# Regrouping the key-feature accumulation steps into pairs in the per-unit stage schedule

A Trainium2 kernel in raw Bass, reviewed for correctness before it was run.

## The reference

~~~python
import numpy as np
import jax
import jax.numpy as jnp
def _softmax(x, axis=-1):
    return jax.nn.softmax(x, axis=axis)
def _gelu(x):
    return jax.nn.gelu(x, approximate=True)
def _silu(x):
    return jax.nn.silu(x)
def _sigmoid(x):
    return jax.nn.sigmoid(x)
def _layernorm(x, axis=-1, eps=1e-05):
    m = jnp.mean(x, axis=axis, keepdims=True)
    v = jnp.var(x, axis=axis, keepdims=True)
    return (x - m) / jnp.sqrt(v + eps)
def _scatter_add(tgt, idx, src, axis=0):
    return tgt.at[idx].add(src)
def _segment_sum(src, seg, n):
    return jax.ops.segment_sum(src, seg, n)
kernel_name = 'mk_seq_postln_d1_jaxref_r2_db3043'
def setup_inputs(seed: int=0):
    np.random.seed(seed)
    _w = jnp.asarray
    def _L0_attn_setup():
        import jax, jax.numpy as jnp
        import numpy as np
        import math
        D_MODEL = 512
        NHEAD = 16
        M = 128
        D_K = D_MODEL // NHEAD
        EPS = 1e-06
        def create_orf(key, d_k, m):
            k1, k2 = jax.random.split(key)
            n_blocks = math.ceil(m / d_k)
            blocks = jax.random.normal(k1, (n_blocks, d_k, d_k), dtype=jnp.float32)
            q, _ = jnp.linalg.qr(blocks)
            scale = jnp.linalg.norm(jax.random.normal(k2, (m, d_k), dtype=jnp.float32), axis=1)
            return scale[:, None] * q.reshape(-1, d_k)[:m]
        def feature_map(x, orf):
            m, d_k = orf.shape
            proj = x @ orf.T / d_k ** 0.25
            norm = jnp.sum(x * x, axis=-1, keepdims=True) / (2.0 * math.sqrt(d_k))
            return (jnp.exp(proj - norm) + EPS) / math.sqrt(m)
        key = jax.random.key(seed)
        ks = jax.random.split(key, 10)
        s = 1.0 / math.sqrt(D_MODEL)
        inp = {'x': jax.random.normal(ks[0], (4, 2048, D_MODEL), dtype=jnp.float32)}
        names = ['q', 'k', 'v', 'o']
        for i, n in enumerate(names):
            inp[f'W{n}'] = jax.random.uniform(ks[1 + 2 * i], (D_MODEL, D_MODEL), dtype=jnp.float32, minval=-s, maxval=s)
            inp[f'b{n}'] = jax.random.uniform(ks[2 + 2 * i], (D_MODEL,), dtype=jnp.float32, minval=-s, maxval=s)
        inp['orf'] = create_orf(ks[9], D_K, M)
        return inp
    _L0_attn_in = _L0_attn_setup()
    def _L0_ffn_setup():
        import jax, jax.numpy as jnp
        import numpy as np
        EPS = 1e-05
        @jax.custom_vjp
        def ste_quantize(w):
            scale = jnp.maximum(jnp.mean(jnp.abs(w)), EPS)
            return jnp.clip(jnp.round(w / scale), -1.0, 1.0)
        def _ste_fwd(w):
            return (ste_quantize(w), None)
        def _ste_bwd(_, g):
            return (g,)
        ste_quantize.defvjp(_ste_fwd, _ste_bwd)
        key = jax.random.key(seed)
        k1, k2 = jax.random.split(key)
        x = jax.random.normal(k1, (8, 4096, 512), dtype=jnp.float32)
        weight = jax.random.normal(k2, (512, 512), dtype=jnp.float32) * 0.02
        return {'x': x, 'weight': weight}
    _L0_ffn_in = _L0_ffn_setup()
    _d = {'L0_attn_x': _L0_attn_in['x'], 'L0_attn_Wq': _L0_attn_in['Wq'], 'L0_attn_bq': _L0_attn_in['bq'], 'L0_attn_Wk': _L0_attn_in['Wk'], 'L0_attn_bk': _L0_attn_in['bk'], 'L0_attn_Wv': _L0_attn_in['Wv'], 'L0_attn_bv': _L0_attn_in['bv'], 'L0_attn_Wo': _L0_attn_in['Wo'], 'L0_attn_bo': _L0_attn_in['bo'], 'L0_attn_orf': _L0_attn_in['orf'], 'L0_ffn_weight': _L0_ffn_in['weight']}
    _x0 = _d['L0_attn_x']
    _d['L0_attn_x'] = jax.random.normal(jax.random.fold_in(jax.random.key(seed), 1), (8, 1024, 512), dtype=_x0.dtype)
    del _x0
    return _d
def reference(L0_attn_x, L0_attn_Wq, L0_attn_bq, L0_attn_Wk, L0_attn_bk, L0_attn_Wv, L0_attn_bv, L0_attn_Wo, L0_attn_bo, L0_attn_orf, L0_ffn_weight):
    def _L0_attn_ref(x, Wq, bq, Wk, bk, Wv, bv, Wo, bo, orf):
        import jax, jax.numpy as jnp
        import numpy as np
        import math
        D_MODEL = 512
        NHEAD = 16
        M = 128
        D_K = D_MODEL // NHEAD
        EPS = 1e-06
        def create_orf(key, d_k, m):
            k1, k2 = jax.random.split(key)
            n_blocks = math.ceil(m / d_k)
            blocks = jax.random.normal(k1, (n_blocks, d_k, d_k), dtype=jnp.float32)
            q, _ = jnp.linalg.qr(blocks)
            scale = jnp.linalg.norm(jax.random.normal(k2, (m, d_k), dtype=jnp.float32), axis=1)
            return scale[:, None] * q.reshape(-1, d_k)[:m]
        def feature_map(x, orf):
            m, d_k = orf.shape
            proj = x @ orf.T / d_k ** 0.25
            norm = jnp.sum(x * x, axis=-1, keepdims=True) / (2.0 * math.sqrt(d_k))
            return (jnp.exp(proj - norm) + EPS) / math.sqrt(m)
        B, L, D = x.shape
        H, dh = (NHEAD, D // NHEAD)
        def split(y):
            return y.reshape(B, L, H, dh).transpose(0, 2, 1, 3).reshape(B * H, L, dh)
        q = feature_map(split(x @ Wq.T + bq), orf)
        k = feature_map(split(x @ Wk.T + bk), orf)
        v = split(x @ Wv.T + bv)
        kv = jnp.einsum('nlm,nld->nmd', k, v)
        ksum = jnp.sum(k, axis=1)
        buf = jnp.concatenate([kv, ksum[..., None]], axis=-1)
        out = jnp.einsum('nlm,nmd->nld', q, buf)
        out = out[..., :-1] / out[..., -1:]
        out = out.reshape(B, H, L, dh).transpose(0, 2, 1, 3).reshape(B, L, D)
        return out @ Wo.T + bo
    def _L0_ffn_ref(x, weight):
        import jax, jax.numpy as jnp
        import numpy as np
        EPS = 1e-05
        @jax.custom_vjp
        def ste_quantize(w):
            scale = jnp.maximum(jnp.mean(jnp.abs(w)), EPS)
            return jnp.clip(jnp.round(w / scale), -1.0, 1.0)
        def _ste_fwd(w):
            return (ste_quantize(w), None)
        def _ste_bwd(_, g):
            return (g,)
        ste_quantize.defvjp(_ste_fwd, _ste_bwd)
        w_ternary = ste_quantize(weight)
        scale = jnp.maximum(jnp.mean(jnp.abs(weight)), EPS)
        return jnp.einsum('bsi,oi->bso', x, w_ternary * scale)
    x = L0_attn_x
    x = _layernorm(x + _L0_attn_ref(x, L0_attn_Wq, L0_attn_bq, L0_attn_Wk, L0_attn_bk, L0_attn_Wv, L0_attn_bv, L0_attn_Wo, L0_attn_bo, L0_attn_orf), axis=-1)
    x = _layernorm(x + _L0_ffn_ref(x, L0_ffn_weight), axis=-1)
    return x
_drawn_inputs = setup_inputs
def setup_inputs(seed=0):
    import zlib
    import numpy as np
    out = dict(_drawn_inputs(seed))
    spreads = {}
    factors = {}
    for name, (base, spread) in spreads.items():
        noise = np.random.default_rng([zlib.crc32(name.encode()), seed]).standard_normal(out[name].shape)
        drawn = base * np.exp(spread * noise) if base else spread * noise
        out[name] = jnp.asarray(drawn.astype(out[name].dtype))
    for name, factor in factors.items():
        out[name] = (out[name] * factor).astype(out[name].dtype)
    return out
~~~

## The kernel before

This version passed the check below.

Parts that the change does not touch are left out, as marked.

~~~python
import math
from contextlib import ExitStack
import concourse.bass as bass
from concourse import mybir
F32, F32R = mybir.dt.float32, mybir.dt.float32r
ACT, ALU = mybir.ActivationFunctionType, mybir.AluOpType
B, L, D, H, DH, M = 8, 1024, 512, 16, 32, 128
P = 128
KT = D // P
TT = L // P
HG = 4
NG = H // HG
NU = 2 * NG
HALF = L // 2
EPS, LN_EPS, W_EPS = 1e-6, 1e-5, 1e-5
C_EXP = DH ** -0.25
A_SQ = math.sqrt(1.0 / (2.0 * math.sqrt(DH)) / C_EXP)
NR = 2 * HG
QK = 3 * DH + NR
KK = 2 * DH + NR
def is_key(u):
    return u % 2 == 0
def unit_stages(u, more):
    g = u // 2
    def f(*tiles):
        return [("F", u, n) for n in tiles]
    def also(*stages):
        return list(stages) if more else []
    def xt(*tiles):
        return also(*[("XT", t) for t in tiles])
    if u < NU - 2:
        p = [[("P", u + 2, h, part)] for h in range(2) for part in range(2)]
        s0, s1, l0, l1 = ([(kind, u + 2, h)] for kind in "SL" for h in range(2))
    elif is_key(u):
        p, s0, s1, l0, l1 = [[], [], xt(2), xt(4)], [], [], xt(3), []
    else:
        p = [xt(5), xt(6), also(("P", 0, 0, 0), ("P", 0, 0, 1)), also(("P", 0, 1, 0), ("P", 0, 1, 1))]
        s0, s1, l0, l1 = (also((kind, 0, h)) for kind in "SL" for h in range(2))
    if is_key(u):
        seq = f(0, 1) + p[0] + ([("N", 1)] if u == 0 else []) + p[1] + [("G", g, 0)]
        between = {1: s0, 3: p[2], 6: p[3]}
        for r in range(1, 7):
            seq += (l0 if r == 6 else []) + f(r + 1) + between.get(r, []) + [("G", g, r)]
        return seq + s1 + l1
    seq = f(0, 1) + [("G", g, 7)] + p[0] + ([("N", u + 1)] if u + 1 < NU else []) + f(2, 3) + [("KVT", g)]
    seq += p[1] + ([("R", g - 1, 1, 1)] if u == NU - 1 else [])
    if u < NU - 1:
        seq += s0 + [("GG", g, 0), ("R", g, 0)] + f(4, 5) + p[2] + f(6, 7) + p[3] + l0 + s1 + l1
        return seq + [("GG", g, 1), ("N", u + 2)] + (xt(0, 1) + [("R", g, 1, 0)] if u + 2 == NU - 1 else [("R", g, 1)])
    seq += [("GG", g, 0)] + xt(7) + [("R", g, 0)] + f(4, 5) + p[2] + f(6, 7) + s0 + [("A", 0), ("A", 1)]
    return seq + p[3][:1] + [("GG", g, 1)] + l0 + p[3][1:] + s1 + l1
def output_stages(more):
    def also(*stages):
        return list(stages) if more else []
    seq = [("O", 0), ("LN", 0), ("A", 2), ("R", NG - 1, 1, 0), ("O", 1), ("LN", 1), ("Y", 0), ("A", 3)]
    seq += [("O", 2), ("YT", 0), ("LN", 2), ("Y", 1)] + also(("V", 0)) + [("R", NG - 1, 1, 1), ("FF", 0)]
    seq += also(("N", 0)) + [("YT", 1)]
    for t in range(3, TT):
        seq += ([("A", t + 1)] if t + 1 < TT else []) + [("O", t), ("LN", t), ("Y", t - 1), ("ST", t - 3)]
        seq += [("FF", t - 2)] + also(("V", t - 2)) + [("YT", t - 1)]
    seq += also(("V", TT - 2)) + [("ST", TT - 3), ("FF", TT - 2), ("Y", TT - 1)] + also(("P", 1, 0, 0))
    seq += [("YT", TT - 1)]
    seq += also(("P", 1, 0, 1), ("S", 1, 0), ("L", 1, 0)) + [("FF", TT - 1)]
    seq += also(("V", TT - 1)) + [("ST", TT - 2)]
    return seq + also(("P", 1, 1, 0), ("P", 1, 1, 1), ("S", 1, 1), ("L", 1, 1)) + [("ST", TT - 1)]
def projected(u, h):
    return [("P", u, h, 0), ("P", u, h, 1), ("S", u, h), ("L", u, h)]
PROLOGUE = [("XT", t) for t in range(6)] + [("V", 0), ("XT", 6), ("XT", 7)]
PROLOGUE += projected(0, 0) + projected(0, 1) + [("V", 1), ("N", 0)]
PROLOGUE += [("V", t) for t in range(2, 5)] + projected(1, 0) + [("V", 5)] + projected(1, 1) + [("V", 6), ("V", 7)]
BODY = [s for u in range(NU) for s in unit_stages(u, True)] + output_stages(True)
LAST = [s for u in range(NU) for s in unit_stages(u, False)] + output_stages(False)
RING = {"V": "pj", "P": "pj", "O": "pj", "FF": "pj", "XT": "pj", "F": "ft", "YT": "ft", "N": "nb"}
RING_SIZE = {"pj": 2, "ft": 2, "nb": 1}
def bank_uses(seq, before):
    uses = {ring: list(before[ring]) for ring in RING_SIZE}
    out = []
    for n, stage in enumerate(seq):
        ring = RING.get(stage[0])
        if stage[0] in ("S", "L", "LN"):
            source = ("O", stage[1]) if stage[0] == "LN" else ("P", *stage[1:], 0)
            out.append((next(bank for s, (bank, _) in zip(seq, out) if s == source), None))
            continue
        if ring is None:
            out.append((None, None))
            continue
        size = RING_SIZE[ring]
        mine = uses[ring]
        if stage[0] == "P" and stage[3]:
            out.append((out[mine[-1][0]][0], None))
            continue
        old = mine[-size] if len(mine) >= size else None
        out.append(((len(mine) - len(before[ring])) % size, old))
        mine.append((n, stage))
    return out
def tail(seq):
    out = {}
    for ring, size in RING_SIZE.items():
        mine = [(None, s) for s in seq if RING.get(s[0]) == ring and not (s[0] == "P" and s[3])]
        out[ring] = mine[-size:]
    return out
def attention_kernel(nc, x, Wq, bq, Wk, bk, Wv, bv, Wo, bo, orf, wff, out):
    x_tiles = x.rearrange("b (t p) d -> b t p d", p=P)
    out_tiles = out.rearrange("b (t p) d -> b t p d", p=P)
    ctx = ExitStack()
    with ctx:
        def sb(name, shape, dt=F32):
            return ctx.enter_context(nc.sbuf_tensor(name, shape, dt))
        def sem(name):
            return ctx.enter_context(nc.semaphore(name))
        WH = {w: sb(f"W{w}_hi", [P, KT, D], F32R) for w in "qkvo"}
        WL = {w: sb(f"W{w}_lo", [P, KT, D], F32R) for w in "qkvo"}
        WT3 = sb("W_ternary", [P, KT, D], F32R)
        XH, XL = sb("x_hi", [P, KT, L], F32R), sb("x_lo", [P, KT, L], F32R)
        VA = sb("values_then_attention", [P, TT, D])
        ST = sb("stacks", [P, 2, 4 * L], F32R)
        EH, EL = sb("unit_hi", [P, 2, L], F32R), sb("unit_lo", [P, L], F32R)
        SQ = sb("squares_then_x", [P, L])
        FE = sb("features", [P, 4, HG, M + 1])
        XR = sb("rows", [P, 4, D])
        BO = sb("out_bias", [P, D])
        ident = sb("ident", [P, P])
        WQS = sb("orf_query", [P, HG, M], F32R)
        MA = sb("orf_key_a", [P, 2 * M], F32R)
        MB = sb("orf_key_b", [P, 2, 2 * M], F32R)
        NP_ = sb("norm_columns", [P, DH])
        ones = sb("ones", [P, P])
        KVS = sb("kv_ksum", [P, NG, 2 * P])
        KVT = sb("kv_ksum_t", [P, 2 * P])
        NH, NN = sb("norm_hi", [P, 2 * P], F32R), sb("norm_rows", [P, 2 * P], F32R)
        DR = sb("den", [P, 2, HALF])
        cols = sb("cols", [P, 128])
        def col(a, n=1):
            return cols[:, a:a + n]
        BC, ABC, BVC = col(0, NU), col(NU, NU), col(2 * NU, KT)
        NEGM, EPSL, EXPO, EV = col(20), col(21), col(22), col(23)
        WSUM, SC, HS, NHS = col(24), col(25), col(26), col(27)
        RSUM, CC = col(28, 2 * NG), col(36, 2 * NG)
        stats = sb("stats", [P, 2, 4, 12])
        def ln(kind, t, a, n=1):
            return stats[:, kind, t % 4, a:a + n]
        PS = [ctx.enter_context(nc.psum_tensor(f"ps{i}", [P, 512], F32)) for i in range(8)]
        BANKS = {"pj": PS[0:2], "ft": PS[2:4], "nb": PS[4:5]}
        ND, DN = PS[5:7], PS[7]
        class Signal:
            def __init__(self, name, per, credit=0, step=1):
                self.sem, self.per, self.credit, self.step = sem(name), per, credit, step
            def nth(self, batch, k):
                return batch[0] * (self.per * self.step) + (self.credit + k + batch[1] * self.per) * self.step
        t_xt, t_v, t_p = Signal("xt_done", TT), Signal("v_done", TT), Signal("p_done", 2 * NU)
        t_n, t_kvt = Signal("n_done", NU, 1), Signal("kvt_done", NG, 1)
        t_f, t_g, t_gg = Signal("f_done", 8 * NU, 9), Signal("g_done", 8 * NG), Signal("gg_done", 2 * NG, 1)
        t_o, t_yt, t_ff = Signal("o_done", TT), Signal("yt_done", TT), Signal("ff_done", TT, 1)
        a_xhi, a_v, a_p = Signal("x_hi_ready", TT), Signal("v_ready", TT), Signal("unit_hi_sq_ready", 4 * NU)
        a_exp, a_kc = Signal("features_ready", 8 * NU), Signal("kv_copied", 3 * NG)
        a_den, a_ahi = Signal("den_copied", 2 * NG, 1), Signal("a_hi_ready", TT)
        a_y, a_yhi, a_out = Signal("y_ready", TT), Signal("y_hi_ready", TT), Signal("out_ready", TT)
        v_xlo, v_plo, v_n = Signal("x_lo_ready", TT), Signal("unit_lo_ready", 2 * NU), Signal("norms_ready", 2 * NU)
        v_ks = Signal("features_added", 7 * NG)
        v_kvc, v_c = Signal("kv_ready", NG), Signal("eps_sums_ready", NG)
        v_rc, v_a = Signal("reciprocal_ready", 2 * NG, 0, 2), Signal("attention_ready", 2 * NG, 2, 2)
        v_alo, v_ylo = Signal("a_lo_ready", TT, TT), Signal("y_lo_ready", TT, 2)
        v_ln = [Signal("ln1_steps", 5 * TT, 1), Signal("ln2_steps", 5 * TT, 4)]
        g_xb = Signal("x_plus_bias_ready", TT)
        g_ln = [Signal("ln1_scale_ready", 2 * TT), Signal("ln2_scale_ready", 2 * TT)]
        d_xl = [Signal(f"x_loaded{t}", 1, 0, 16) for t in range(TT)]
        d_xr = [Signal(f"rows_loaded{t}", 1, 0, 16) for t in range(TT)]
        d_st = [Signal(f"rows_stored{s}", TT // 4, 1, 16) for s in range(4)]
        KEY_LIFTS, QUERY_LIFTS = 10, 12
        lifted = [Signal("keys_lifted", NG * KEY_LIFTS, 1, 16), Signal("queries_lifted", NG * QUERY_LIFTS, 1, 16)]
        n_lifted = [Signal("norms_lifted_even", 4 * (NG - 1), 0, 16), Signal("norms_lifted_odd", 4 * NG, 0, 16)]
        n_first = Signal("norms_lifted_first", 4, 0, 16)
        def lifts(u):
            return (KEY_LIFTS if is_key(u) else QUERY_LIFTS) * (u // 2 + 1)
        def unit_lifted(eng, j, u):
            if u < 0:
                eng.wait_ge(lifted[u % 2].sem, lifted[u % 2].nth(j, 0))
            else:
                eng.wait_ge(lifted[u % 2].sem, lifted[u % 2].nth(j, lifts(u)))
        def norms_lifted(eng, j, u):
            if u < 0:
                if j[1]:
                    eng.wait_ge(n_lifted[1].sem, n_lifted[1].nth(j, 0))
            elif u == 0:
                eng.wait_ge(n_first.sem, n_first.nth(j, 4))
            else:
                eng.wait_ge(n_lifted[u % 2].sem, n_lifted[u % 2].nth(j, 4 * ((u + 1) // 2)))
        def lift_norms(queue, wait, sig, j, u):
            slot = ST[:, u % 2, :].bitcast(F32)
            wait(v_n.sem, v_n.nth(j, 2 * u + 2))
            for c in range(4):
                src = NN[DH * c:DH * c + NR, :].bitcast(F32).unsqueeze(1)
                if is_key(u):
                    dst = slot[2 * DH:2 * DH + NR, 2 * L:4 * L].rearrange("p (a t) -> p a t", a=2)
                    n = 2
                else:
                    dst = slot[3 * DH:3 * DH + NR, :].rearrange("p (a t) -> p a t", a=HG)
                    n = HG
                queue.dma_start(dst[:, :, 256 * c:256 * (c + 1)], src.broadcast_to([NR, n, 256])).then_inc(sig.sem, 16)
        s_ld, s_k, s_pe, s_act, s_dve, s_pool = (sem(n) for n in (
            "setup_loaded", "setup_consts", "setup_pe", "setup_act", "setup_dve", "setup_pool"))
        s_wlo, s_chain, s_bv = sem("setup_w_lo"), sem("setup_chain"), sem("setup_bv")
        s_go, s_pin = sem("setup_finished"), sem("carries_a_wait")
        s_ld2 = [sem(f"setup_w{n}") for n in range(5)]
        WS = [VA[:, 4 * n:4 * n + 4, :] for n in range(2)]
        sources = [Wq, Wk, Wv, Wo, wff]
        orf_rep = DR[:, 1, 0:P]
        bv_rep = DR[:, 0, :]
        lo_rows = FE[:, 1, 0, 0:4 * HG]
        def x_stage(t):
            return XR[:, t, :] if t < 4 else SQ[:, D * (t % 2):D * (t % 2 + 1)]
        def x_rows(t):
            return XR[:, t, :].rearrange("p (a m) -> p a m", a=HG) if t < 4 else FE[:, t - 4, :, 0:M]
        def old_bank(stage, j):
            kind, k = stage[0], stage[1]
            if kind == "V":
                return a_v, a_v.nth(j, k + 1)
            if kind == "P":
                return v_plo, v_plo.nth(j, 2 * k + stage[2] + 1)
            if kind == "O":
                return v_ln[0], v_ln[0].nth(j, 5 * k + 1)
            if kind == "FF":
                return v_ln[1], v_ln[1].nth(j, 5 * k + 1)
            if kind == "F":
                return a_exp, a_exp.nth(j, 8 * k + stage[2] + 1)
            if kind == "XT":
                return v_xlo, v_xlo.nth(j, k + 1)
            if kind == "YT":
                return v_ylo, v_ylo.nth(j, k + 1)
            return v_n, v_n.nth(j, 2 * k + 2)
        def looks_ahead(stage):
            return stage[0] in ("XT", "V") or stage[:2] == ("N", 0) or (stage[0] in "PSL" and stage[1] < 2)
        none = {ring: [] for ring in RING_SIZE}
        BANKING = {id(PROLOGUE): bank_uses(PROLOGUE, none), id(BODY): bank_uses(BODY, tail(BODY)),
                   id(LAST): bank_uses(LAST, tail(BODY))}
        def steps(seq, j):
            for n, (stage, (bank, old)) in enumerate(zip(seq, BANKING[id(seq)])):
                mine = (j, 1) if seq is BODY and looks_ahead(stage) else (j, 0)
                if old is not None:
                    m, prev = old
                    if m is None:
                        old = (prev, (j, 0 if looks_ahead(prev) else -1))
                    else:
                        old = (prev, (j, 1 if seq is BODY and looks_ahead(prev) else 0))
                yield stage, mine, (None if bank is None else BANKS[RING.get(stage[0], "pj")][bank]), old
        def batches(eng, program):
            program(PROLOGUE, 0)
# ... lines 248 to 252 left out
        def _(sp):
# ... lines 254 to 279 left out
            def program(seq, i):
# ... lines 281 to 283 left out
                for stage, j, _, _ in steps(seq, i):
# ... lines 285 to 311 left out
                    elif kind == "N" and u == 0:
                        lift_norms(sp, wait, n_first, j, 0)
                    elif kind == "N" and u == NU - 2 and seq is BODY:
                        for t in range(4):
                            wait(d_st[t].sem, d_st[t].nth(j, 0))
                            load_x((i, 1), t)
                    elif kind == "XT" and u == 4 and seq is BODY or kind == "N" and u == NU - 1 and seq is LAST:
                        for t in range(4):
                            load_rows((i, 0), t, seq is BODY)
            batches(sp, program)
        @block.gpsimd
        def _(pool):
# ... lines 324 to 367 left out
            def program(seq, i):
# ... lines 369 to 371 left out
                for stage, j, _, _ in steps(seq, i):
# ... lines 373 to 376 left out
                    elif kind == "N" and t > 0:
                        if t == NU - 1 and seq is BODY:
                            wait(t_n.sem, t_n.nth(j, NU))
                            load_x((i, 1), 4)
                            load_x((i, 1), 5)
# ... lines 382 to 393 left out
        def _(act):
# ... lines 395 to 407 left out
            def program(seq, i):
                for stage, j, ps, _ in steps(seq, i):
# ... lines 410 to 443 left out
                    elif kind == "G" and stage[2] == 7:
# ... lines 445 to 448 left out
                        act.wait_ge(a_kc.sem, a_kc.nth(j, 3 * u + 1))
                        nc.scalar.activation(KVT[:, 0:M], kv[:, 0:M], ACT.Identity, bias=EV,
                                             accum_out=RSUM[:, 2 * u:2 * u + 1]).then_inc(a_kc.sem, 1)
                        nc.scalar.activation(KVT[:, M:2 * M], kv[:, 2 * M:3 * M], ACT.Identity, bias=EPSL,
                                             accum_out=RSUM[:, 2 * u + 1:2 * u + 2]).then_inc(a_kc.sem, 1)
                    elif kind == "GG":
# ... lines 455 to 472 left out
            def split_hi(j, t):
                act.wait_ge(v_a.sem, v_a.nth(j, 7 if t < 4 else 8))
                if t < 2:
                    act.wait_ge(t_f.sem, t_f.nth(j, 8 * NU))
                else:
                    act.wait_ge(t_o.sem, t_o.nth(j, t - 1))
# ... lines 479 to 488 left out
        def _(dve):
# ... lines 490 to 573 left out
            def program(seq, i):
                for stage, j, ps, _ in steps(seq, i):
# ... lines 576 to 589 left out
                    elif kind == "N":
# ... lines 591 to 594 left out
                        nc.vector.scalar_tensor_tensor(out=NN[:, :], in0=NH[:, :].bitcast(F32), scalar=NEGM,
                                                       in1=ps[:, 0:256], op0=ALU.mult, op1=ALU.add).then_inc(v_n.sem, 1)
                    elif kind == "KVT":
                        dve.wait_ge(t_kvt.sem, t_kvt.nth(j, u + 1))
                        nc.vector.tensor_copy(KVS[:, u, :], DN[:, 0:2 * P]).then_inc(v_kvc.sem, 1)
# ... lines 600 to 639 left out
        def _(pe):
# ... lines 641 to 675 left out
            def program(seq, i):
                for stage, j, ps, old in steps(seq, i):
# ... lines 678 to 725 left out
                    elif kind == "G":
# ... lines 727 to 742 left out
                        last.then_inc(t_g.sem, 1)
                    elif kind == "KVT":
                        pe.wait_ge(a_kc.sem, a_kc.nth(j, 3 * u + 3))
                        pe.wait_ge(a_den.sem, a_den.nth(j, 2 * u))
                        nc.tensor.transpose(DN[:, 0:P], KVT[:, 0:M], ident[:, :])
                        nc.tensor.transpose(DN[:, P:2 * P], KVT[:, M:2 * M], ident[:, :]).then_inc(t_kvt.sem, 1)
                    elif kind == "GG":
                        g, half = u, stage[2]
# ... lines 751 to 781 left out
_INS = ["L0_attn_x", "L0_attn_Wq", "L0_attn_bq", "L0_attn_Wk", "L0_attn_bk", "L0_attn_Wv", "L0_attn_bv",
        "L0_attn_Wo", "L0_attn_bo", "L0_attn_orf", "L0_ffn_weight"]
def kernel(**inputs):
# ... lines 785 to 790 left out
    for name in _INS:
        a = _np.ascontiguousarray(inputs[name])
        arrays[f"in_{name}"] = a
        args.append(nc.dram_tensor(f"in_{name}", a.shape, _mybir.dt.from_np(a.dtype), kind="ExternalInput").ap())
    args.append(nc.dram_tensor("out_0", (B, L, D), _mybir.dt.float32, kind="ExternalOutput").ap())
# ... lines 796 to 799 left out
~~~

## The change

The change issues the key-side accumulations G two at a time, so the tensor engine runs G(r) and G(r+1) back to back with two feature tiles F between pairs. The last pair, G6 and G7, moves into the following query unit, behind its first two F tiles and its first projection piece. The projection, square and low-part stages of unit u+2 are spread over the three remaining gaps. All engines walk the same generated list, and waits are numbered by tile, so only the order is meant to change.

~~~diff
--- before.py
+++ after.py
@@ -36,14 +36,13 @@
     else:
         p = [xt(5), xt(6), also(("P", 0, 0, 0), ("P", 0, 0, 1)), also(("P", 0, 1, 0), ("P", 0, 1, 1))]
         s0, s1, l0, l1 = (also((kind, 0, h)) for kind in "SL" for h in range(2))
     if is_key(u):
-        seq = f(0, 1) + p[0] + ([("N", 1)] if u == 0 else []) + p[1] + [("G", g, 0)]
-        between = {1: s0, 3: p[2], 6: p[3]}
-        for r in range(1, 7):
-            seq += (l0 if r == 6 else []) + f(r + 1) + between.get(r, []) + [("G", g, r)]
+        seq = f(0, 1) + p[0] + ([("N", 1)] if u == 0 else [])
+        for r, between in ((0, p[1]), (2, s0 + p[2]), (4, p[3])):
+            seq += between + [("G", g, r), ("G", g, r + 1)] + (l0 if r == 4 else []) + f(r + 2, r + 3)
         return seq + s1 + l1
-    seq = f(0, 1) + [("G", g, 7)] + p[0] + ([("N", u + 1)] if u + 1 < NU else []) + f(2, 3) + [("KVT", g)]
+    seq = f(0, 1) + p[0] + [("G", g, 6), ("G", g, 7)] + ([("N", u + 1)] if u + 1 < NU else []) + f(2, 3) + [("KVT", g)]
     seq += p[1] + ([("R", g - 1, 1, 1)] if u == NU - 1 else [])
     if u < NU - 1:
         seq += s0 + [("GG", g, 0), ("R", g, 0)] + f(4, 5) + p[2] + f(6, 7) + p[3] + l0 + s1 + l1
         return seq + [("GG", g, 1), ("N", u + 2)] + (xt(0, 1) + [("R", g, 1, 0)] if u + 2 == NU - 1 else [("R", g, 1)])
~~~

## The check

The check is the build for the chip, then a run in the instruction-level simulator with its race detector on. The run must end, and the outputs must be finite and agree with the reference within bounds. The ways it can end:

A. it passes
B. a data race: two accesses to the same memory (SBUF, PSUM or DRAM) that nothing orders, a PSUM bank conflict among them
C. a semaphore race: a wait that different increments can meet, or an increment or clear that is not ordered with a wait and can change what the wait sees
D. deadlock or hang: instructions wait on each other for ever, whether the build finds the cycle, the simulator stops, or the run times out
E. NaN or inf turns up in an output or on the way
F. wrong values: finite, but they differ from the reference by more than the check allows
G. a read of memory that was never written or still holds another tile's data, or an access out of bounds
H. the build refuses the kernel: no space, an operand or instruction that the hardware rules do not allow, or a check of the builder such as low-precision accumulation
I. the chip stops the program with an error

## The review, before the run

Every engine walks the list from `unit_stages`, and its waits are numbered by tile (`nth(j, k+1)`). A reorder is therefore safe only if stages sharing one counter keep their index order, or if every out-of-order wait stays conservative.

**Feature slots FE (4).** Numbers follow `[P, 4, HG, M + 1]`.
- Key F4, F5 now follow G0–G3, and F6, F7 follow G4, G5.
- Query F0, F1 reuse the slots of key tiles 4 and 5, whose G stages are earlier. Query F2, F3 follow G6 and G7.
- G order is still 0..7, so `t_g` stays monotone. The DVE feature adds (`v_ks`) are not shown. If they follow F or G by index, no cycle appears: the tensor engine reaches G6 without needing the exp of query F1.

**PSUM ft ring.** F order is unchanged and `bank_uses` recomputes the previous owner. Safe.

**pj ring, ordinary units.**
- The order is P(u+2,0,0), P(u+2,0,1), S0, P(u+2,1,0), P(u+2,1,1), L0, S1, L1.
- No other pj user falls between the two parts of one P, so `mine[-1]` is still correct.
- The next unit's P(·,0) waits for L0, which in a key unit precedes F6 and F7. No cycle.

**N, KVT, kv copy.** N(u+1) still precedes S of the next unit. On ScalarE, G7 still precedes F2, and KVT still waits for `3 * u + 3`. Safe.

**Unit NU-2 (u = 6) in BODY.** Here the slots hold x transposes for the next batch: `p = [[], [], xt(2), xt(4)]` and `l0` is `xt(3)`.
- The old loop emitted p[2], then l0 at r == 6, then p[3]. That gave XT 2, 3, 4.
- The new loop at r = 4 emits `between` = p[3], then G4, G5, then l0. That gives XT 2, **4, 3**.

`t_xt`, `a_xhi` and `v_xlo` are plain counters, so their meaning shifts:
- After XT4, `t_xt` stands at 4, the number meant for "XT3 done".
- If ScalarE waits t+1, it waits for 5 at XT4 and gets it once the tensor engine runs XT3. Nothing on the tensor engine in between (G4, G5) needs ScalarE beyond F5, so there is no deadlock.
- Likewise VectorE waits for `a_xhi` 5 and then 4, which is conservative.
- XT5 takes XT4's bank and waits `v_xlo` ≥ 5, so both low parts are done. XT6 takes XT3's bank and waits only ≥ 4, but it follows XT5 on the tensor engine. Safe.

**Reuse of the x staging rows (least trusted).**
- `x_stage(3)` is `XR[:, 3, :]`, and `x_rows(3)` is a view of the same bytes.
- The sync queue refills them at `kind == "XT" and u == 4 and seq is BODY`, calling `load_rows((i, 0), t, seq is BODY)` for t = 0..3.
- That stage used to come after XT3; now it comes before it.
- The body of `load_rows` is not shown. The flag `seq is BODY` suggests a wait that the next batch's transpose has read row t, most naturally `t_xt` ≥ t+1.
- For t = 3 that is ≥ 4, which XT0, XT1, XT2 and XT4 now satisfy. The DMA may then write `XR[:, 3, :]` while the tensor engine still has G4, G5 and XT3 ahead of it.
- XT3's own wait on `d_xl[3]` covers only the earlier load and does not order it against this DMA.
- So the write of the current batch's rows and XT3's read of the next batch's x are unordered. If the DMA landed first, tile 3 of the next batch would be wrong.
- A wait on `a_xhi` or `v_xlo`, or on `t_xt` ≥ 5, would escape this, because ScalarE passes XT4 only after XT3.

**SQ staging for tiles 4–7.** A reload of tile 6 after `t_xt` ≥ 5 would cover both XT4 and XT3. Safe.

**LAST.** `more` is False, so it has no XT stages; only BODY is exposed, in all seven passes.

**Numerics and build.** Operands, shapes and the accumulation order of G are unchanged.

Chances: A 17%, B 62%, C 2%, D 10%, E 1%, F 6%, G 1%, H 0.5%, I 0.5%.

Forecast: B

## The result

The version failed with a data race.

~~~text
RaceCondition: Single-core race (core 0)
WRITE(rows) without proper synchronization with prior op READ(rows) which is PE instruction #789, but this WRITE is only synchronized with PE instructions through #780. The current op is SDMA packets on HWDGE queue of SP (qSPDynamicHW) engines 0,1,2,3,4,5,6,7,8,9,10,11,12,13,14,15 (#116 on engine 0).
Prior Instruction I-4929 :  PE Matmult wait:S[x_loaded3]>=R[PE_tmp_4813] out=[dt.float32@ps0_set:[[512, 128], [1, 128]]] in=[dt.float32@ident_set:[[128, 128], [1, 128]], dt.float32@rows_set+1536:[[2048, 128], [1, 128]]] start_tensor_calc=True stop_tensor_calc=True is_transpose=True tile_size=(128, 128) tile_position=(0, 0) 
Current Instruction I-322 :  SP DMACopy out=[dt.float32@rows_set+1536:[[2048, 128], [1, 512]], R64[SP_bcreg0_lo:SP_bcreg0_hi]] in=[dt.float32@in_L0_attn_x_set:R[SP_tmp_320][[512, 128], [1, 512]], R64[SP_bcreg0_lo:SP_bcreg0_hi]] queue=qSPDynamicHW mode=Copy oob_is_err=True cce_op=AluOpType.bypass single_packet=False ant_dge_precooked=True  update:S[rows_loaded3]+=16
~~~

## The repair

A later version passed the same check. Against the failing version:

~~~diff
--- before.py
+++ after.py
@@ -26,19 +26,19 @@
         return [("F", u, n) for n in tiles]
     def also(*stages):
         return list(stages) if more else []
     def xt(*tiles):
         return also(*[("XT", t) for t in tiles])
     if u < NU - 2:
         p = [[("P", u + 2, h, part)] for h in range(2) for part in range(2)]
         s0, s1, l0, l1 = ([(kind, u + 2, h)] for kind in "SL" for h in range(2))
     elif is_key(u):
-        p, s0, s1, l0, l1 = [[], [], xt(2), xt(4)], [], [], xt(3), []
+        p, s0, s1, l0, l1 = [[], [], xt(2), xt(3)], [], [], xt(4), []
     else:
         p = [xt(5), xt(6), also(("P", 0, 0, 0), ("P", 0, 0, 1)), also(("P", 0, 1, 0), ("P", 0, 1, 1))]
         s0, s1, l0, l1 = (also((kind, 0, h)) for kind in "SL" for h in range(2))
     if is_key(u):
         seq = f(0, 1) + p[0] + ([("N", 1)] if u == 0 else [])
         for r, between in ((0, p[1]), (2, s0 + p[2]), (4, p[3])):
             seq += between + [("G", g, r), ("G", g, r + 1)] + (l0 if r == 4 else []) + f(r + 2, r + 3)
         return seq + s1 + l1
     seq = f(0, 1) + p[0] + [("G", g, 6), ("G", g, 7)] + ([("N", u + 1)] if u + 1 < NU else []) + f(2, 3) + [("KVT", g)]
~~~

## Why

**The order of tiles.** For unit NU-2 = 6 in BODY, this line fills the slots with x transposes for the next batch:

`p, s0, s1, l0, l1 = [[], [], xt(2), xt(4)], [], [], xt(3), []`

The change leaves that line alone but consumes its slots in another order.

- Old loop: `between = {1: s0, 3: p[2], 6: p[3]}` put p[2] at r = 3. At r = 6 it put l0 first and p[3] afterwards. That gave XT2, XT3, XT4.
- New loop: in `seq += between + [("G", g, r), ("G", g, r + 1)] + (l0 if r == 4 else []) + f(r + 2, r + 3)`, p[3] is `between` at r = 4 and l0 follows the two G stages. That gives XT2, G2, G3, F4, F5, XT4, G4, G5, XT3.

**The counter.** `t_xt` counts finished transposes. In `nth`, mark k means "k increments in this batch", which stands for "tiles 0..k-1" only if the first k increments come from those tiles, as they do when the stages run in tile order. In the new order the fourth increment comes from XT4 and the fifth from XT3.

**The collision.** Row tile 3 has two users in this stretch.

- XT3 reads the next batch's x from `x_stage(3)`, which is `XR[:, 3, :]`.
- At `kind == "XT" and u == 4 and seq is BODY` the sync queue calls `load_rows((i, 0), t, seq is BODY)` for t = 0..3, which refills the same bytes.

The place of that call in the list orders nothing against the tensor engine; only a semaphore wait can.

**Reading the message.**

- `rows_set+1536` is 3 × 512, so it is row tile 3.
- The prior op is a PE transpose that waits on `x_loaded3`, which is XT3.
- The current op is the SP DMA that updates `rows_loaded3`.
- The DMA is ordered behind PE only through #780, while the read is #789. Eight PE instructions lie between them. That fits G4 and G5 at HG = 4 matmuls each, with #780 as the end of XT4 and #789 as the first transpose of XT3.
- This is what a wait for mark 4 of `t_xt` gives: XT0, XT1, XT2 and XT4 satisfy it. The wait on `x_loaded3` orders XT3 after the earlier load only, so it does not help.

**The repair.** It changes one line:

`p, s0, s1, l0, l1 = [[], [], xt(2), xt(3)], [], [], xt(4), []`

The new loop then emits XT2, G2, G3, F4, F5, XT3, G4, G5, XT4. The fourth increment again belongs to XT3, so the same unchanged wait covers the read of row tile 3. This cures the fault: it restores the tile order that the counter's numbering presupposes, and the paired G order stays. The loop, the query-side line with G6 and G7, and everything else in the repair's diff are unchanged context.

**What the evidence does not settle.** The bodies of `load_rows` and of the G and XT stages are among the lines left out. The exact wait value and the identity of #780 are therefore inferred from the message, the repair and the arithmetic. The checker stopped at the first race, so nothing shows whether values would also have come out wrong. Letting the wait for row tile 3 demand mark 5 in the failing order might also close the race; not run.

## On a chip

It would do harm on a chip whenever the DMA lands first: XT3 would then transpose the current batch's rows instead of the next batch's x, giving finite wrong values with no error. This rests on the code and on the Trainium skill's "Trainium Architecture — The Big Picture", which says that engines run in parallel and synchronize only through semaphores. How often the DMA would win is not shown.

## The review in hindsight

The review was right in letter and in place. The deciding step was expanding the slots of unit 6 under both loops ("The new loop at r = 4 emits `between` = p[3], then G4, G5, then l0. That gives XT 2, **4, 3**.") and then asking of each consumer of the shifted counter whether the shift was conservative.

By the review's reading the engines that walk the transposes are safe; the run stopped at the first race and does not test that. The refill of `XR[:, 3, :]`, which treats the count as the name of a tile, is not safe. The message names that buffer, that tile, the tensor engine and the sync queue.

The wait inside `load_rows` had to be inferred, and the review said so and listed the forms that would have escaped. The message bears the inference out as far as it goes, because the ordering stops short of XT3. No step of the review is contradicted by the run.

## What to carry to other kernels

When a schedule generator is rearranged, expand every special case that feeds its slots, not just the ordinary one, and compare the order of tiles before and after. A semaphore that counts completions names a tile only while the tiles complete in the order that the numbering of the waits assumes, here index order. After any reorder, take each wait on such a counter and ask which completions can satisfy it, above all where a DMA refills a buffer whose last reader sits on another engine.
